# A change to a kernel

A Trainium2 kernel in Tile. Each change is traced through the code before it is run; then its result is given, and at the end why.

## The reference

~~~python
import numpy as np
import jax
import jax.numpy as jnp
def _softmax(x, axis=-1):
    return jax.nn.softmax(x, axis=axis)
def _gelu(x):
    return jax.nn.gelu(x, approximate=True)
def _silu(x):
    return jax.nn.silu(x)
def _sigmoid(x):
    return jax.nn.sigmoid(x)
def _layernorm(x, axis=-1, eps=1e-05):
    m = jnp.mean(x, axis=axis, keepdims=True)
    v = jnp.var(x, axis=axis, keepdims=True)
    return (x - m) / jnp.sqrt(v + eps)
def _scatter_add(tgt, idx, src, axis=0):
    return tgt.at[idx].add(src)
def _segment_sum(src, seg, n):
    return jax.ops.segment_sum(src, seg, n)
kernel_name = 'mk_gnn_ffn_d1_gnn_r8_3a3d5f'
def setup_inputs(seed: int=0):
    np.random.seed(seed)
    _w = jnp.asarray
    def _rec_inputs():
        import jax
        import jax.numpy as jnp
        _gk = jax.random.key(seed)
        x = -0.0003713 + 1 * jax.random.normal(jax.random.fold_in(_gk, 1), (6250, 256), jnp.float32)
        _s = jax.random.randint(jax.random.fold_in(_gk, 2), (50000,), 0, 6250, jnp.int32)
        _d = jax.random.randint(jax.random.fold_in(_gk, 3), (50000,), 0, 6250, jnp.int32)
        _loop = jnp.arange(6250, dtype=jnp.int32)
        src = jnp.concatenate([_s, _d, _loop])
        dst = jnp.concatenate([_d, _s, _loop])
        _o = jnp.argsort(dst, stable=True)
        src = src[_o]
        dst = dst[_o]
        return (x, src, dst)
    x, src, dst = _rec_inputs()
    def _L0_gnn_setup():
        import jax, jax.numpy as jnp
        import numpy as np
        N_NODES = 6250
        N_EDGES = 200000
        IN_FEATS = 256
        N_HIDDEN = 256
        key = jax.random.key(seed)
        k1, k2, k3, k4 = jax.random.split(key, 4)
        features = jax.random.normal(k1, (N_NODES, IN_FEATS), dtype=jnp.float32)
        edge_src = jax.random.randint(k2, (N_EDGES,), 0, N_NODES, dtype=jnp.int32)
        edge_dst = jax.random.randint(k3, (N_EDGES,), 0, N_NODES, dtype=jnp.int32)
        W = jax.random.normal(k4, (IN_FEATS, N_HIDDEN), dtype=jnp.float32) * (1.0 / np.sqrt(IN_FEATS))
        b = jnp.zeros((N_HIDDEN,), dtype=jnp.float32)
        return {'features': features, 'edge_src': edge_src, 'edge_dst': edge_dst, 'W': W, 'b': b}
    _L0_gnn_all = _L0_gnn_setup()
    _L0_gnn_in = {k: v for k, v in _L0_gnn_all.items() if k in ('W', 'b')}
    del _L0_gnn_all
    def _L0_ffn_setup():
        import jax, jax.numpy as jnp
        import numpy as np
        TOP_K = 2
        LN_EPS = 1e-05
        key = jax.random.key(seed)
        ks = jax.random.split(key, 8)
        B, S, D, E, H = (16, 1024, 256, 8, 1024)
        x = jax.random.normal(ks[0], (B, S, D), dtype=jnp.float32)
        Wr = jax.random.normal(ks[1], (D, E), dtype=jnp.float32) * 0.1
        br = jnp.zeros((E,), dtype=jnp.float32)
        ln_g = jnp.ones((E, D), dtype=jnp.float32)
        ln_b = jnp.zeros((E, D), dtype=jnp.float32)
        W1 = jax.random.normal(ks[2], (E, D, H), dtype=jnp.float32) * (1.0 / np.sqrt(D))
        b1 = jnp.zeros((E, H), dtype=jnp.float32)
        W2 = jax.random.normal(ks[3], (E, H, D), dtype=jnp.float32) * (1.0 / np.sqrt(H))
        b2 = jnp.zeros((E, D), dtype=jnp.float32)
        return {'x': x, 'Wr': Wr, 'br': br, 'ln_g': ln_g, 'ln_b': ln_b, 'W1': W1, 'b1': b1, 'W2': W2, 'b2': b2}
    _L0_ffn_all = _L0_ffn_setup()
    _L0_ffn_in = {k: v for k, v in _L0_ffn_all.items() if k in ('Wr', 'br', 'ln_g', 'ln_b', 'W1', 'b1', 'W2', 'b2')}
    del _L0_ffn_all
    return {'x': x, 'src': src, 'dst': dst, 'L0_gnn_W': _L0_gnn_in['W'], 'L0_gnn_b': _L0_gnn_in['b'], 'L0_ffn_Wr': _L0_ffn_in['Wr'], 'L0_ffn_br': _L0_ffn_in['br'], 'L0_ffn_ln_g': _L0_ffn_in['ln_g'], 'L0_ffn_ln_b': _L0_ffn_in['ln_b'], 'L0_ffn_W1': _L0_ffn_in['W1'], 'L0_ffn_b1': _L0_ffn_in['b1'], 'L0_ffn_W2': _L0_ffn_in['W2'], 'L0_ffn_b2': _L0_ffn_in['b2']}
def reference(x, src, dst, L0_gnn_W, L0_gnn_b, L0_ffn_Wr, L0_ffn_br, L0_ffn_ln_g, L0_ffn_ln_b, L0_ffn_W1, L0_ffn_b1, L0_ffn_W2, L0_ffn_b2):
    import jax
    import jax.numpy as jnp
    def _L0_gnn_ref(features, edge_src, edge_dst, W, b):
        import jax, jax.numpy as jnp
        import numpy as np
        N_NODES = 6250
        N_EDGES = 200000
        IN_FEATS = 256
        N_HIDDEN = 256
        ones = jnp.ones(edge_src.shape[0], dtype=features.dtype)
        out_deg = jax.ops.segment_sum(ones, edge_src, num_segments=N_NODES)
        in_deg = jax.ops.segment_sum(ones, edge_dst, num_segments=N_NODES)
        norm_src = jax.lax.rsqrt(jnp.maximum(out_deg, 1.0))
        norm_dst = jax.lax.rsqrt(jnp.maximum(in_deg, 1.0))
        xw = features @ W
        msg = xw[edge_src] * norm_src[edge_src][:, None]
        agg = jax.ops.segment_sum(msg, edge_dst, num_segments=N_NODES)
        h = agg * norm_dst[:, None] + b
        return jax.nn.relu(h)
    def _L0_ffn_ref(x, Wr, br, ln_g, ln_b, W1, b1, W2, b2):
        import jax, jax.numpy as jnp
        import numpy as np
        TOP_K = 2
        LN_EPS = 1e-05
        B, S, D = x.shape
        N = B * S
        xt = x.reshape(N, D)
        logits = xt @ Wr + br
        probs = jax.nn.softmax(logits, axis=-1)
        top_p, top_idx = jax.lax.top_k(probs, TOP_K)
        weights = top_p / top_p.sum(axis=-1, keepdims=True)
        mu = xt.mean(axis=-1, keepdims=True)
        var = ((xt - mu) ** 2).mean(axis=-1, keepdims=True)
        xn = (xt - mu) * jax.lax.rsqrt(var + LN_EPS)
        xe = xn[None, :, :] * ln_g[:, None, :] + ln_b[:, None, :]
        h = jax.nn.gelu(jnp.einsum('end,edh->enh', xe, W1) + b1[:, None, :], approximate=False)
        y = jnp.einsum('enh,ehd->end', h, W2) + b2[:, None, :]
        y_tok = jnp.transpose(y, (1, 0, 2))
        sel = jnp.take_along_axis(y_tok, top_idx[:, :, None], axis=1)
        out = (weights[:, :, None] * sel).sum(axis=1)
        return out.reshape(B, S, D)
    x = x + _L0_gnn_ref(_layernorm(x, axis=-1), src, dst, L0_gnn_W, L0_gnn_b)
    x = x + _L0_ffn_ref(_layernorm(x, axis=-1)[None], L0_ffn_Wr, L0_ffn_br, L0_ffn_ln_g, L0_ffn_ln_b, L0_ffn_W1, L0_ffn_b1, L0_ffn_W2, L0_ffn_b2)[0]
    return x
_drawn_inputs = setup_inputs
def setup_inputs(seed=0):
    import zlib
    import numpy as np
    out = dict(_drawn_inputs(seed))
    spreads = {'L0_gnn_b': (0.0, 0.1),
     'L0_ffn_br': (0.0, 0.1),
     'L0_ffn_ln_g': (1.0, 0.2),
     'L0_ffn_ln_b': (0.0, 0.1),
     'L0_ffn_b1': (0.0, 0.1),
     'L0_ffn_b2': (0.0, 0.1)}
    factors = {}
    for name, (base, spread) in spreads.items():
        noise = np.random.default_rng([zlib.crc32(name.encode()), seed]).standard_normal(out[name].shape)
        drawn = base * np.exp(spread * noise) if base else spread * noise
        out[name] = jnp.asarray(drawn.astype(out[name].dtype))
    for name, factor in factors.items():
        out[name] = (out[name] * factor).astype(out[name].dtype)
    return out
~~~

## The kernel

This version passes the check below. Parts that the changes do not touch are left out, as marked.

~~~python
from contextlib import ExitStack
from functools import partial
import concourse.bass as bass
import concourse.tile as tile
from concourse import mybir
from concourse._compat import with_exitstack
from concourse.masks import make_identity
F32 = mybir.dt.float32
BF16 = mybir.dt.bfloat16
I32 = mybir.dt.int32
AF = mybir.ActivationFunctionType
ALU = mybir.AluOpType
AX = mybir.AxisListType
PSUM = bass.MemoryType.PSUM
DRAM = bass.MemoryType.DRAM
P = 128
EPS = 1e-5
@with_exitstack
def gnn_then_moe(
    ctx: ExitStack,
    tc: tile.TileContext,
    x: bass.AP,
    src: bass.AP,
    dst: bass.AP,
    gnn_w: bass.AP,
    gnn_b: bass.AP,
    wr: bass.AP,
    br: bass.AP,
    wcat: bass.AP,
    out: bass.AP,
):
    nc = tc.nc
    N, D = x.shape
    NE = src.shape[0]
    E = wr.shape[1]
    KD = D // P
    WROW = wcat.shape[1]
    H = (WROW - 2 * KD - D) * P // (KD * P + D + 1)
    HC = H // P
    NT = -(-N // P)
    NPAD = NT * P
    LASTROWS = N - (NT - 1) * P
    GT = 7
    NG = NT // GT
    assert NT % GT == 0
    FULL = NE // P
    REST = NE - FULL * P
    NCH = FULL + (1 if REST else 0)
    CE = 14
    HALF = CE // 2
    BE = CE * P
    NBE = -(-NE // BE)
    LASTE = NE - (NBE - 1) * BE
    LASTC = -(-LASTE // P)
    NCOL = NBE * CE
    assert NBE <= P
    WIN = P
    NOWHERE = -1000000
    GC = 32
    LO = P
    NHI = NT
    NCP = -(-NCH // GC) * GC
    MW = D + 4
    NMSG = 42
    LEAD = 12
    BEHIND = 10
    TB = 256
    SB = TB // P
    NB = (2 * N + E * (TB - 1)) // TB
    GS = (5, 5, 5, 4, 4, 4, 4, 4, 4, 3, 3, 2, 2)
    assert sum(GS) == NT
    GMAX = max(GS)
    STEPN = BE * N / NE
    STEPN = int(STEPN * 16) / 16
    SLACK = 48.0
    CLOSE = []
    for t in range(NT):
        CLOSE.append(min(NBE - 1, max(0, -int(-((t + 1) * P + SLACK) // STEPN) - 1)))
    CLOSE[NT - 1] = NBE - 1
    for t in range(NT):
        for b in range(CLOSE[t] + 1, NBE):
            assert STEPN * b - SLACK >= (t + 1) * P or t == NT - 1
    SEGN, OVER = 1024, 256
    RING = SEGN + OVER
    NSEG = max(1, -(-(NPAD - OVER) // SEGN))
    def seg(b):
        return min(NSEG - 1, int(max(0.0, STEPN * b - SLACK) // SEGN))
    for t in range(NT):
        assert 0 <= t * P - SEGN * seg(CLOSE[t]) <= RING - P
    STEPS = []
    for g in range(len(GS) - 1):
        n = P * sum(GS[: g + 1])
        full = (2 * n - E * TB // 2 + TB // 4) / TB - 2 * (1 - n / N) - 0.25
        if 2 * n > E * TB * 5 / 4 - 1:
            full = max(full, E - 2)
        STEPS.append(max(0, int(full)) - sum(STEPS) if n > E * P else 0)
    n = P * sum(GS[:-1])
    SURE = min(sum(STEPS), max(0, (2 * n - E * (TB - 1)) // TB))
    STEPS.append(NB - SURE)
    LIKELY = -(-(2 * N + E * TB // 2) // TB) + 1 - sum(STEPS[:-1])
    PARTS = (LIKELY, 3, STEPS[-1] - LIKELY - 3)
    assert min(PARTS) > 0
    MMAX = max(STEPS)
    CAPR = -(-N // TB) * TB + TB
    BLANK = E * CAPR
    GONE = BLANK + TB
    NXS = GONE + 2 * P
    XW = D + 4
    OW2 = KD * H
    OB1 = OW2 + HC * D
    OG = OB1 + HC
    OB = OG + KD
    OB2 = OB + KD
    assert WROW == OB2 + D
    dram = ctx.enter_context(tc.tile_pool(name="dram", bufs=1, space=DRAM))
    const = ctx.enter_context(tc.tile_pool(name="const", bufs=1))
    route = ctx.enter_context(tc.tile_pool(name="route", bufs=1))
    ytab = dram.tile([NPAD, D], F32, name="ytab")
    ptab = dram.tile([NPAD, 3 * D], BF16, name="ptab")
    stray = dram.tile([NPAD + P, MW], F32, name="stray")
    strayT = dram.tile([P, KD + 1, NPAD], F32, name="strayT")
    xs = dram.tile([NXS, XW], F32, name="xs")
    ys = dram.tile([sum(STEPS[:-1]), P, SB, D], F32, name="ys")
    wr_sb = const.tile([P, KD, E], F32, name="wr_sb")
    gw_sb = const.tile([P, KD, D], F32, name="gw_sb")
    gb_sb = const.tile([P, D], F32, name="gb_sb")
    br_sb = const.tile([P, E], F32, name="br_sb")
    split = LASTROWS // 32 * 32
    msgp = ctx.enter_context(tc.tile_pool(name="msg", bufs=1))
    msgs = msgp.tile([P, NMSG * MW], F32, name="msgs")
    msg = [msgs[:, i * MW : (i + 1) * MW] for i in range(NMSG)]
    NPART = 3
    PW = NPART * D
    PWB = PW + 12
    NMSB = NMSG * MW * 2 // PWB
    msb = [msgs[:].bitcast(BF16)[:, i * PWB : (i + 1) * PWB] for i in range(NMSB)]
    SWITCH = 12 * CE
    assert SWITCH % NMSG == 0 and NMSB > LEAD + 2
    assert NMSG <= NCH - 1 and NMSG <= 2 * GC
    edges = ctx.enter_context(tc.tile_pool(name="edges", bufs=1))
    srcT = edges.tile([P, NCOL], I32, name="srcT")
    relT = edges.tile([P, NCOL], F32, name="relT")
    win_i = edges.tile([1, NBE], I32, name="win_i")
    iota_w = edges.tile([P, WIN], F32, name="iota_w")
    def rsqrt(pool, v, n, tag, eps=None):
        if eps is not None:
            w = pool.tile([P, n], F32, tag=tag + "_w", name=tag + "_w")
            nc.vector.tensor_scalar(w, v, eps, None, op0=ALU.add)
            v = w
        half = pool.tile([P, n], I32, tag=tag + "_i", name=tag + "_i")
        nc.vector.tensor_scalar(half, v.bitcast(I32), 1, None, op0=ALU.logical_shift_right)
        guess = pool.tile([P, n], I32, tag=tag + "_g", name=tag + "_g")
        nc.vector.tensor_scalar(guess, half, -1.0, 1597463007.0, op0=ALU.mult, op1=ALU.add)
        y = guess.bitcast(F32)
        a = pool.tile([P, n], F32, tag=tag + "_a", name=tag + "_a")
        r = pool.tile([P, n], F32, tag=tag + "_r", name=tag + "_r")
        hv = pool.tile([P, n], F32, tag=tag + "_h", name=tag + "_h")
        nc.vector.tensor_scalar(hv, v, -0.5, None, op0=ALU.mult)
        for _ in range(3):
            if n == 1:
                nc.vector.scalar_tensor_tensor(a, y, hv, y, op0=ALU.mult, op1=ALU.mult)
            else:
                nc.vector.tensor_tensor(a, y, y, ALU.mult)
                nc.vector.tensor_tensor(a, a, hv, ALU.mult)
            nc.vector.scalar_tensor_tensor(r, a, 1.5, y, op0=ALU.add, op1=ALU.mult)
            y = r
        return r
    early_stack = ExitStack()
    early = early_stack.enter_context(tc.tile_pool(name="early", bufs=1))
    xres = early.tile([P, NT, D], F32, name="xres")
    in_rows = {n: early.tile([NBE, BE], I32, name=f"{n}_rows") for n in ("src", "dst")}
    s_f, dst_f = (in_rows[n][:].bitcast(F32) for n in ("src", "dst"))
    inside = s_f
    flag_i = early.tile([1, 1], I32, name="flag_i")
    starts = list(range(0, NCP, GC))
    with tc.manual_schedule(), tc.tile_pool(
        name="hl", bufs=1
    ) as hl, tc.tile_pool(
        name="rows", bufs=1
    ) as rows, tc.tile_pool(
        name="s1o", bufs=2
    ) as s1o, tc.tile_pool(
        name="rowsp", bufs=2, space=PSUM
    ) as rowsp, tc.tile_pool(
        name="s1h", bufs=1, space=PSUM
    ) as s1h:
        flat = hl.tile([P, NCP], I32, name="src_flat")
        lo = hl.tile([P, NCP], BF16, name="src_lo")
        hi = hl.tile([P, NCP], BF16, name="src_hi")
        iota_lo = hl.tile([P, LO, GC], BF16, name="iota_lo")
        iota_hi = hl.tile([P, NHI, GC], BF16, name="iota_hi")
        zeros = const.tile([P, SB * XW], F32, name="zeros")
        if FULL < NCP:
            nc.vector.memset(flat[:, FULL:NCP], NPAD - 1)
        low = (NBE - 1) // 32 * 32
        nc.vector.memset(in_rows["src"][low:, :], 0)
        nc.vector.memset(in_rows["dst"][low:, :], NOWHERE)
        nc.vector.memset(xres[:, NT - 1, :], 0.0)
        nc.vector.memset(zeros, 0.0)
        first_i = rows.tile([NMSG, P], I32, name="first_i")
        nc.scalar.dma_start(first_i, src[: NMSG * P].rearrange("(c p) -> c p", p=P))
        nc.sync.dma_start(flat[:, :FULL], src[: FULL * P].rearrange("(p c) -> p c", p=P))
        if REST:
            nc.sync.dma_start(
                flat[:REST, FULL:NCH], src[FULL * P :].rearrange("(p c) -> p c", c=1)
            )
        for name, v in (("src", src), ("dst", dst)):
            for b0, b1 in ((0, 48), (48, NBE - 1)):
                nc.scalar.dma_start(
                    in_rows[name][b0:b1, :],
                    v[b0 * BE : b1 * BE].rearrange("(p c) -> p c", c=BE),
                )
            nc.scalar.dma_start(
                in_rows[name][NBE - 1 : NBE, :LASTE],
                v[(NBE - 1) * BE :].rearrange("(p c) -> p c", p=1),
            )
        for g in range(NG):
            t0, t1 = g * GT, min((g + 1) * GT, NT - 1)
            nc.sync.dma_start(
                xres[:, t0:t1, :],
                x[t0 * P : t1 * P, :].rearrange("(t p) d -> p t d", p=P),
            )
        for r0, r1 in ((0, split), (split, LASTROWS)):
            nc.sync.dma_start(
                xres[r0:r1, NT - 1, :], x[(NT - 1) * P + r0 : (NT - 1) * P + r1, :]
            )
        nc.sync.dma_start(gw_sb, gnn_w.rearrange("(k p) d -> p k d", p=P))
        nc.sync.dma_start(wr_sb, wr.rearrange("(k p) e -> p k e", p=P))
        nc.sync.dma_start(
            gb_sb, bass.AP(tensor=gnn_b.tensor, offset=gnn_b.offset, ap=[[0, P], [1, D]])
        )
        nc.sync.dma_start(
            br_sb, bass.AP(tensor=br.tensor, offset=br.offset, ap=[[0, P], [1, E]])
        )
        nc.sync.dma_start(
            xs[BLANK : BLANK + TB, :].rearrange("(p s) d -> p (s d)", p=P), zeros
        )
        sflat = strayT.rearrange("p k n -> p (k n)")
        whole = (KD + 1) * NPAD // 512 * 512
        nc.sync.dma_start(
            sflat[:, :whole].rearrange("p (a c) -> p a c", c=512),
            zeros[:, None, :512].to_broadcast([P, whole // 512, 512]),
        )
        if whole < (KD + 1) * NPAD:
            nc.sync.dma_start(sflat[:, whole:], zeros[:, : (KD + 1) * NPAD - whole])
        def steps_of(v, pattern, base=0, by=0):
            nc.gpsimd.iota(v, pattern=pattern, base=base, channel_multiplier=by,
                           allow_small_or_imprecise_dtypes=True)
        steps_of(iota_hi, [[1, NHI], [0, GC]])
        steps_of(iota_lo, [[1, LO], [0, GC]])
        ident = const.tile([P, P], F32, name="ident")
        make_identity(nc, ident)
        pcol = const.tile([P, 1], F32, name="pcol")
        steps_of(pcol, [[0, 1]], 0, 1)
        steps_of(iota_w, [[1, WIN]])
        for i in range(NMSG):
            nc.gpsimd.memset(msg[i][:, D : D + 1], 1.0)
        after = const.tile([P, P], F32, name="after")
        nc.gpsimd.memset(after, 1.0)
        nc.gpsimd.affine_select(
            out=after, in_=after, compare_op=ALU.is_gt, fill=0.0, base=0,
            pattern=[[1, P]], channel_multiplier=-1,
        )
        ones = const.tile([P, P], F32, name="ones")
        nc.gpsimd.memset(ones, 1.0)
        tok1 = const.tile([P, NT], F32, name="tok1")
        steps_of(tok1, [[P, NT]], 1, 1)
        order = const.tile([P, E], F32, name="order")
        steps_of(order, [[-1, E]], E)
        first_row = const.tile([P, E], F32, name="first_row")
        steps_of(first_row, [[CAPR, E]])
        step_no = const.tile([P, MMAX], F32, name="step_no")
        steps_of(step_no, [[1, MMAX]])
        first_f = rows.tile([NMSG, P], F32, name="first_f")
        nc.scalar.copy(first_f, first_i)
        ptF = rowsp.tile([P, 4, P], F32, tag="ptE", name="ptF")
        nc.tensor.transpose(ptF[:, 0, :NMSG], first_f, ident[:NMSG, :NMSG])
        firstT = rows.tile([P, NMSG], I32, name="firstT")
# ... lines 279 to 286 left out
        def digits(v, lo, hi, n):
            for op, by, to in ((ALU.bitwise_and, LO - 1, lo), (ALU.logical_shift_right, 7, hi)):
                part = rows.tile([P, NCP], I32, tag="part", name="part")[:, :n]
                nc.vector.tensor_scalar(part, v, by, None, op0=op)
                nc.vector.tensor_copy(to, part)
        digits(flat, lo, hi, NCP)
        hist = s1h.tile([P, NT], F32, name="hist")
        chunks = iter(starts)
        def counts(m):
            for _, c0 in zip(range(m), chunks):
                oh_hi = s1o.tile([P, NHI, GC], BF16, tag="oh_hi", name="oh_hi")
# ... lines 298 to 301 left out
                oh_lo = s1o.tile([P, LO, GC], BF16, tag="oh_lo", name="oh_lo")
# ... lines 303 to 312 left out
        sums = rows.tile([P, NT], F32, name="sums")
        mean_n = rows.tile([P, NT], F32, name="mean_n")
        sqs = rows.tile([P, NT], F32, name="sqs")
        junk = rows.tile([P, D], F32, name="junk")
        srcP = srcT.rearrange("p (b j) -> p j b", j=CE)
        relP = relT.rearrange("p (b j) -> p j b", j=CE)
        def turn(v, to, j0):
            m = min(4, CE - j0)
            pt = rowsp.tile([P, 4, P], F32, tag="ptE", name="ptE")
            for j in range(j0, j0 + m):
                nc.tensor.transpose(
                    pt[:, j - j0, :NBE], v[:, j * P : (j + 1) * P], ident[:NBE, :NBE]
                )
            nc.scalar.copy(to[:, j0 : j0 + m, :], pt[:, :m, :NBE])
        counts(5)
        ident_b = rows.tile([P, P], BF16, name="ident_b")
        nc.vector.tensor_copy(ident_b, ident)
        lo_e = rows.tile([P, NMSG], BF16, name="lo_e")
        hi_e = rows.tile([P, NMSG], BF16, name="hi_e")
        digits(firstT, lo_e, hi_e, NMSG)
        loT = rows.tile([P, NMSG, P], BF16, name="loT")
        ohe_hi = rows.tile([P, NMSG, NHI], BF16, name="ohe_hi")
        for c0 in range(0, NMSG, GC):
            n = min(GC, NMSG - c0)
            oh_lo = s1o.tile([P, LO, GC], BF16, tag="oh_lo", name="oh_lo")
# ... lines 338 to 345 left out
            for d0 in range(0, n, 4):
                m = min(4, n - d0)
                ptb = rowsp.tile([P, 4, P], BF16, tag="ptB", name="ptB")
# ... lines 349 to 352 left out
        late = rows.tile([NBE, 1], F32, name="late")
# ... lines 354 to 356 left out
        base = rows.tile([NBE, 1], F32, name="base")
# ... lines 358 to 363 left out
        top = rows.tile([NBE, 1], F32, name="top")
# ... lines 365 to 367 left out
        w_f = rows.tile([NBE, 1], F32, name="w_f")
        nc.vector.tensor_tensor(w_f, dst_f[:, 0:1], top, ALU.min)
        nc.vector.tensor_tensor(w_f, w_f, base, ALU.max)
        rel = rows.tile([NBE, BE], F32, name="rel")
# ... lines 372 to 377 left out
        win_f = rows.tile([NBE, 1], F32, name="win_f")
# ... lines 379 to 387 left out
        for n, one in enumerate(turns):
# ... lines 389 to 393 left out
            if n == 5:
                wrow = rowsp.tile([1, P], F32, tag="wrow", bufs=1, name="wrow")
                nc.tensor.transpose(wrow[:, :NBE], win_f, ident[:NBE, :NBE])
                within = rows.tile([NBE, 1], F32, name="within")
# ... lines 398 to 404 left out
                total = rowsp.tile([P, 1], F32, tag="total", bufs=1, name="total")
                nc.tensor.matmul(total, ones[:NBE, :], within, start=True, stop=True)
        nc.vector.tensor_copy(win_i, wrow[:, :NBE])
        flag_f = rows.tile([1, 1], F32, name="flag_f")
# ... lines 409 to 412 left out
        dump_xs = const.tile([P, 2], F32, name="dump_xs")
        dump_out = const.tile([P, 2], F32, name="dump_out")
        valid = const.tile([P, 1], F32, name="valid")
# ... lines 416 to 426 left out
        deg = rows.tile([P, NT], F32, name="deg")
        nc.vector.tensor_scalar(deg, hist, 1.0, None, op0=ALU.max)
        both = rows.tile([P, 2, NT], F32, name="both")
# ... lines 430 to 432 left out
        rest = rows.tile([P, 2, NT], F32, name="rest")
        parts = [rows.tile([P, 2, NT], BF16, name=f"part{q}") for q in range(3)]
# ... lines 435 to 457 left out
        PK = 5
        per_edge = rows.tile([P, NMSG, 2], F32, name="per_edge")
        for c0 in range(0, NMSG, PK):
            n = min(PK, NMSG - c0)
            pk = rowsp.tile([P, 4, P], F32, tag="ptE", name="pk").rearrange("p a b -> p (a b)")[
# ... lines 463 to 469 left out
            prod = rows.tile([P, PK, 2, NT], F32, tag="prod", name="prod", bufs=2)
# ... lines 471 to 485 left out
    with tc.If(n_stray > 0):
        with tc.tile_pool(name="sl", bufs=1) as sl, tc.tile_pool(
            name="slp", bufs=1, space=PSUM
        ) as slp:
            before = sl.tile([P, P], F32, name="before")
# ... lines 491 to 495 left out
            dump = sl.tile([P, 1], F32, name="dump")
# ... lines 497 to 502 left out
            mine = sl.tile([P, NCOL], F32, name="mine")
# ... lines 504 to 513 left out
            for j in range(CE):
                ptm = slp.tile([P, P], F32, tag="ptm", name="ptm")
# ... lines 516 to 519 left out
            whole_row = sl.tile([P, MW], F32, name="whole_row")
            nc.vector.memset(whole_row[:, D:], 1.0)
            with tc.For_i(0, NCOL, 1) as c:
                scol = sl.tile([P, 1], I32, name="scol")
                nc.vector.tensor_copy(scol, srcT[:, bass.ds(c, 1)])
                dcol = sl.tile([P, 1], F32, name="dcol")
                nc.vector.tensor_copy(dcol, mine[:, bass.ds(c, 1)])
                raw = sl.tile([P, D], F32, name="raw")
# ... lines 528 to 532 left out
                dT = slp.tile([P, P], F32, name="dT")
                nc.tensor.transpose(dT, dcol.to_broadcast([P, P]), ident)
                same = sl.tile([P, P], F32, name="same")
# ... lines 536 to 538 left out
                earlier = sl.tile([P, P], F32, name="earlier")
                dup = sl.tile([P, 1], F32, name="dup")
# ... lines 541 to 544 left out
                first = sl.tile([P, 1], F32, name="first")
                nc.vector.tensor_scalar(first, dup, 0.0, None, op0=ALU.is_equal)
                keep = sl.tile([P, 1], F32, name="keep")
# ... lines 548 to 550 left out
                to = sl.tile([P, 1], F32, name="to")
                nc.vector.tensor_tensor(to, dcol, dump, ALU.subtract)
                nc.vector.tensor_tensor(to, to, keep, ALU.mult)
                to_i = sl.tile([P, 1], I32, name="to_i")
                nc.vector.tensor_tensor(to_i, to, dump, ALU.add)
                ps = slp.tile([P, MW], F32, name="ps")
                nc.tensor.matmul(ps, same, whole_row, start=True, stop=True)
                sums = sl.tile([P, MW], F32, name="sums")
# ... lines 559 to 564 left out
            for t in range(NT):
                back = sl.tile([P, MW], F32, tag="back", name="back")
                nc.sync.dma_start(back, stray[t * P : (t + 1) * P, :])
                ptb = slp.tile([P, KD + 1, P], F32, tag="ptb", name="ptb")
# ... lines 569 to 573 left out
                turned = sl.tile([P, KD + 1, P], F32, tag="turned", name="turned")
# ... lines 575 to 577 left out
    ringp = ctx.enter_context(tc.tile_pool(name="ring", bufs=2))
    selp = ctx.enter_context(tc.tile_pool(name="sel", bufs=3))
    s3 = ctx.enter_context(tc.tile_pool(name="s3", bufs=2))
    r = ctx.enter_context(tc.tile_pool(name="r", bufs=1))
    fin = ctx.enter_context(tc.tile_pool(name="fin", bufs=2))
    fw = ctx.enter_context(tc.tile_pool(name="fw", bufs=2))
    fh = ctx.enter_context(tc.tile_pool(name="fh", bufs=1))
    mps = ctx.enter_context(tc.tile_pool(name="mps", bufs=2, space=PSUM))
    misc = ctx.enter_context(tc.tile_pool(name="misc", bufs=2, space=PSUM))
    ftp = ctx.enter_context(tc.tile_pool(name="ftp", bufs=1, space=PSUM))
    fhp = ctx.enter_context(tc.tile_pool(name="fhp", bufs=2, space=PSUM))
    fyp = ctx.enter_context(tc.tile_pool(name="fyp", bufs=1, space=PSUM))
    cv_stack = ExitStack()
    cv = cv_stack.enter_context(tc.tile_pool(name="cv", bufs=2))
# ... lines 592 to 598 left out
    cnt = [route.tile([P, E], F32, name=f"cnt{i}") for i in range(2)]
    gone_to = [route.tile([P, E], F32, name=f"gone_to{i}") for i in range(2)]
    left_i = route.tile([1, 1], I32, name="left_i")
    to_all = route.tile([P, SB * (sum(STEPS) + 1)], I32, name="to_all")
# ... lines 603 to 608 left out
    def register(engine, ap, top):
        _, (v,) = nc.values_load_multi_w_load_instructions(
            ap, engines=(engine,), min_val=0, max_val=top,
            skip_runtime_bounds_check_because="made from counts that stay in range",
            bass_reorder=False,
        )
        return v
    def psum():
        return misc.tile([P, 512], F32, tag="misc", name="misc")
    ring = {}
    def open_segment(s):
        v = ring[s] = ringp.tile([P, KD + 1, RING], F32, tag="ring", name="ring")
        n0 = SEGN * s + (OVER if s else 0)
        n1 = min(NPAD, SEGN * s + RING)
        nc.sync.dma_start(v[:, :, n0 - SEGN * s : n1 - SEGN * s], strayT[:, :, n0:n1])
    def finish(b, pm):
        s = seg(b)
        ag = s3.tile([P, D + 1], F32, tag="ag", name="ag")
# ... lines 627 to 652 left out
    def fetch_x(t):
        v = x_of[t] = s3.tile([P, D], F32, tag="x2", name="x2", bufs=17)
        if t < NT - 1:
            nc.sync.dma_start(v, x[t * P : (t + 1) * P, :])
        else:
            nc.vector.memset(v, 0.0)
            for r0, r1 in ((0, split), (split, LASTROWS)):
                nc.sync.dma_start(v[r0:r1, :], x[t * P + r0 : t * P + r1, :])
    def tile_sums(t, sums, c0):
        g, i = place[t]
        if i == 0:
            held[g] = s3.tile([P, GMAX, 2], F32, tag="mv1", name="mv1")
# ... lines 665 to 675 left out
        deg = s3.tile([P, 1], F32, tag="deg", name="deg")
        nc.vector.tensor_scalar(deg, pw[:, D : D + 1], 1.0, None, op0=ALU.max)
        nd = rsqrt(s3, deg, 1, "nd")
        h = s3.tile([P, D], F32, tag="h", name="h")
# ... lines 680 to 685 left out
        st = s3.tile([P, 6], F32, tag="bnst", name="bnst")
# ... lines 687 to 700 left out
    def running(bufs, first, n):
        a, d, i = first, 1, 0
        while d < n:
            b = bufs[i % 2]
            nc.vector.tensor_copy(b[:, :d], a[:, :d])
            nc.vector.tensor_tensor(b[:, d:n], a[:, d:n], a[:, : n - d], ALU.add)
            a, d, i = b, 2 * d, i + 1
        return a
    def route_group(g, t0, mv1):
# ... lines 710 to 715 left out
        rowt = s3.tile([P, GMAX, XW], F32, tag="rowt", name="rowt")
        mv2 = s3.tile([P, GMAX, 2], F32, tag="mv2", name="mv2")
        logits = r.tile([P, GMAX, E], F32, tag="logits", name="logits")[:, :n, :]
        turned = {}
        for q in range(n + 2):
            if q < n:
# ... lines 722 to 725 left out
                st = s3.tile([P, 6], F32, tag="bnst", name="bnst")
# ... lines 727 to 739 left out
            if 0 <= q - 1 < n:
# ... lines 741 to 744 left out
                turned[i] = s3.tile([P, KD, P], F32, tag="xtT", name="xtT", bufs=3)
# ... lines 746 to 748 left out
        shift = s3.tile([P, GMAX], F32, tag="shift", name="shift")[:, :n]
# ... lines 750 to 752 left out
        def lane(v):
            return v[:, :, None].to_broadcast([P, n, E])
        def small(name, w):
            return r.tile([P, w], F32, tag=f"{name}{w}", name=name)
        def wide(name, w=n):
            return r.tile([P, w, E], F32, tag=f"{name}{w}", name=name)
# ... lines 759 to 839 left out
        pos_i = s3.tile([P, 2 * GMAX], I32, tag="pos_i", name="pos_i")
        nc.vector.tensor_copy(pos_i[:, : 2 * n], pos)
        def send(s, i):
            j = s * n + i
            sc = nc.gpsimd.indirect_dma_start(
                out=xs,
                out_offset=bass.IndirectOffsetOnAxis(ap=pos_i[:, j : j + 1], axis=0),
                in_=rowt[:, i, :], in_offset=None,
            )
            for o in scatters + reads + fills:
                tc.declare_no_dep(sc.ins, o.ins, reason="rows of other tokens")
            scatters.append(sc)
        fills = []
        if last_group:
# ... lines 854 to 858 left out
            end_i = r.tile([1, E], I32, name="end_i")
# ... lines 860 to 879 left out
        fb_i = r.tile([P, E], I32, tag="fb_i", name="fb_i")
# ... lines 881 to 884 left out
        fb_j = r.tile([P, E], I32, tag="fb_j", name="fb_j")
# ... lines 886 to 915 left out
        code = s3.tile([P, MMAX], F32, tag="code", name="code", bufs=4)
# ... lines 917 to 935 left out
        row_i = s3.tile([1, MMAX], I32, tag="row_i", name="row_i", bufs=4)
# ... lines 937 to 941 left out
        wrow_i = s3.tile([1, MMAX], I32, tag="wrow_i", name="wrow_i", bufs=4)
# ... lines 943 to 952 left out
    def add_up(rows, to, pair):
        ad = nc.gpsimd.indirect_dma_start(
            out=out, out_offset=bass.IndirectOffsetOnAxis(ap=to, axis=0),
            in_=rows, in_offset=None, compute_op=ALU.add,
        )
        for o in pair:
            tc.declare_no_dep(ad.ins, o.ins, reason="a token is once in a block")
        pair.append(ad)
        adds.append(ad)
    def take_back(m):
        while len(back) < m and taken[0] < len(kept):
            n, to_i = kept[taken[0]]
            rows = [msg[(NCK + SB * taken[0] + s) % NMSG] for s in range(SB)]
            for s in range(SB):
                nc.sync.dma_start(rows[s][:, :D], ys[n, :, s, :])
            back.append((rows, to_i))
            taken[0] += 1
    def add_back():
        if back:
            rows, to_i = back.pop(0)
            pair = []
            for s in range(SB):
                add_up(rows[s][:, :D], to_i[:, s : s + 1], pair)
    taken = [0]
    def expert_steps(todo, forever):
        def load(batch, i):
            g, code, row_i, wrow_i = batch
            rv = register(mybir.EngineType.SP, row_i[0:1, i : i + 1], BLANK)
            xin = fin.tile([P, SB, XW], F32, tag="xin", name="xin")
            reads.append(nc.sync.dma_start(
                xin, xs[bass.ds(rv, TB), :].rearrange("(s p) d -> p s d", p=P)
            ))
            wv = register(mybir.EngineType.SP, wrow_i[0:1, i : i + 1], (E - 1) * P)
            w = wgt[0].tile([P, WROW], F32, tag="w", name="w")
            nc.sync.dma_start(w, wcat[bass.ds(wv, P), :])
            return w, xin, code[:, i : i + 1]
        def turn_in(step):
            w, xin, code = step
            pt = ftp.tile([P, KD, TB], F32, tag="ptf", name="ptf")
# ... lines 992 to 996 left out
            xeT = fw.tile([P, KD, TB], F32, tag="xeT", name="xeT")
# ... lines 998 to 1002 left out
            to = fin.tile([P, SB], F32, tag="to", name="to")
            nc.vector.scalar_tensor_tensor(
                to, xin[:, :, D], 0.0, dump_out, op0=ALU.is_equal, op1=ALU.mult
            )
            to_i = to_all[:, SB * counted[0] : SB * (counted[0] + 1)]
            counted[0] += 1
            nc.vector.scalar_tensor_tensor(
                to_i, xin[:, :, D], -1.0, to, op0=ALU.add, op1=ALU.add
            )
            gate = fin.tile([P, SB], F32, tag="gate", name="gate")
            is1 = fin.tile([P, SB], F32, tag="is1", name="is1")
            nc.vector.tensor_tensor(gate, xin[:, :, D + 1], xin[:, :, D + 2], ALU.subtract)
            nc.vector.scalar_tensor_tensor(
                is1, xin[:, :, D + 3], code, gate, op0=ALU.is_equal, op1=ALU.mult,
            )
            nc.vector.tensor_tensor(gate, is1, xin[:, :, D + 2], ALU.add)
            return w, xeT, to_i, gate
        def put_by():
            while stores:
                yo, to_i = stores.pop(0)
                n = len(kept)
                nc.sync.dma_start(ys[n], yo)
                kept.append((n, to_i))
        ahead = None
        while True:
            if ahead is None:
                put_by()
                while forever and not todo:
                    yield None
                if not todo:
                    return
                ahead = load(*todo.pop(0))
                yield 0.0, XIN_WAIT[0]
                ahead = turn_in(ahead)
                yield 1.0, 1
            w, xeT, to_i, gate = ahead
            ahead = load(*todo.pop(0)) if todo else None
            hT = fh.tile([P, HC, TB], F32, tag="hT", name="hT")
            for c0 in range(0, HC, 2):
                ph = fhp.tile([P, 2, TB], F32, tag="ph", name="ph")
                for c in (c0, c0 + 1):
                    for k in range(KD):
                        nc.tensor.matmul(
                            ph[:, c - c0, :], w[:, k * H + c * P : k * H + (c + 1) * P],
                            xeT[:, k, :], start=(k == 0), stop=(k == KD - 1),
                        )
                    if c == c0:
                        yield 0.88, 0
                if c0 == 2:
                    put_by()
                for c in (c0, c0 + 1):
                    nc.scalar.activation(
                        hT[:, c, :], ph[:, c - c0, :], AF.Gelu,
                        bias=w[:, OB1 + c : OB1 + c + 1],
                    )
                yield 0.88, 0
                if ahead is None and todo and c0 < HC // 2:
                    ahead = load(*todo.pop(0))
            py = fyp.tile([P, SB, D], F32, tag="py", name="py")
            for s in range(SB):
                for c in range(HC):
                    nc.tensor.matmul(
                        py[:, s, :], hT[:, c, s * P : (s + 1) * P],
                        w[:, OW2 + c * D : OW2 + (c + 1) * D],
                        start=(c == 0), stop=(c == HC - 1),
                    )
                    if c % 2:
                        yield 0.88, 0
                if s == 0 and ahead is not None:
                    ahead = turn_in(ahead)
                    yield 1.0, 0
            yb = fin.tile([P, SB, D], F32, tag="yb", name="yb", bufs=1)
            nc.vector.tensor_tensor(
                yb, py, w[:, None, OB2 : OB2 + D].to_broadcast([P, SB, D]), ALU.add
            )
            yo = fin.tile([P, SB, D], F32, tag="yo", name="yo", bufs=3)
            for s in range(SB):
                nc.vector.tensor_scalar(
                    yo[:, s, :], yb[:, s, :], gate[:, s : s + 1], None, op0=ALU.mult
                )
            done[0] += 1
            if deferring[0] and done[0] % 3 == 0:
                stores.append((yo, to_i))
            else:
                pair = []
                sums_out.extend(
                    (now[0] + BEHIND, partial(add_up, yo[:, s, :], to_i[:, s : s + 1], pair))
                    for s in range(SB)
                )
    now = [0]
    XIN_WAIT = [8]
    CHUNKS = [(b, j) for b in range(NBE) for j in range(CE if b < NBE - 1 else LASTC)]
    NCK = len(CHUNKS)
    first_of = {b: i for i, (b, j) in enumerate(CHUNKS) if j == 0}
    end_of = [first_of[b + 1] if b + 1 < NBE else NCK for b in range(NBE)]
    closing = {b: [t for t in range(NT) if CLOSE[t] == b] for b in range(NBE)}
    expect = [
        end_of[CLOSE[sum(GS[: g + 1]) - 1]] + 3 * GS[g] + LEAD + 16 for g in range(len(GS))
    ]
    oh_of = {}
    def gather(i):
        b, j = CHUNKS[i]
        c = b * CE + j
        if i < SWITCH:
            to, table = msg[i % NMSG][:, :D], ytab
        else:
            to, table = msb[(i - SWITCH) % NMSB][:, :PW], ptab
            if i < SWITCH + NMSB:
                nc.vector.memset(msb[i - SWITCH][:, PW : PW + 1], 1.0)
        nc.gpsimd.indirect_dma_start(
            out=to, out_offset=None, in_=table,
            in_offset=bass.IndirectOffsetOnAxis(ap=srcT[:, c : c + 1], axis=0),
        )
    def split_table():
        CV = 2
        def load(t0):
            m = min(CV, NT - t0)
            y = cv.tile([P, CV, D], F32, tag="y", name="y")
            nc.sync.dma_start(
                y[:, :m, :], ytab[t0 * P : (t0 + m) * P, :].rearrange("(t p) d -> p t d", p=P)
            )
            return m, y
        ahead = load(0)
        yield
        for t0 in range(0, NT, CV):
            m, y = ahead
            if t0 + CV < NT:
                ahead = load(t0 + CV)
            part = cv.tile([P, CV, NPART, D], BF16, tag="part", name="part")
            left = cv.tile([P, CV, D], F32, tag="left", name="left")
            nc.scalar.copy(part[:, :m, 0, :], y[:, :m, :])
            yield
            nc.vector.tensor_tensor(left[:, :m, :], y[:, :m, :], part[:, :m, 0, :], ALU.subtract)
            yield
            nc.scalar.copy(part[:, :m, 1, :], left[:, :m, :])
            yield
            nc.vector.tensor_tensor(
                part[:, :m, 2, :], left[:, :m, :], part[:, :m, 1, :], ALU.subtract
            )
            nc.sync.dma_start(
                ptab[t0 * P : (t0 + m) * P, :].rearrange("(t p) c -> p t c", p=P),
                part[:, :m].rearrange("p t q d -> p t (q d)"),
            )
            yield
    def one_hots(b, half):
        n = min(HALF, (CE if b < NBE - 1 else LASTC) - half * HALF)
        if n <= 0:
            return
        c = b * CE + half * HALF
        oh = selp.tile([P, HALF, WIN], F32, tag="oh", name="oh")[:]
        if b * CE >= SWITCH:
            oh = oh.bitcast(BF16)[:, :, :WIN]
        oh_of[b, half] = oh
        nc.vector.tensor_tensor(
            oh[:, :n, :], iota_w[:, None, :].to_broadcast([P, n, WIN]),
            relT[:, c : c + n, None].to_broadcast([P, n, WIN]), ALU.is_equal,
        )
    def run_side(limit):
        spent = 0.0
        while spent < limit:
            able = [t for t in side if t[0] <= now[0]]
            if not able:
                return
            task = min(able, key=lambda t: (t[1], t[0]))
            try:
                cost, wait = next(task[2])
                spent += cost
                task[0] = now[0] + wait
            except StopIteration:
                side.remove(task)
    todo = []
    work = expert_steps(todo, True)
    pace = {"at": 0, "credit": 0.0, "rate": 0.0, "idle": True}
    def run_steps(rate):
        pace["credit"] = min(pace["credit"] + rate, 2.0)
        while pace["credit"] > 0 and pace["at"] <= now[0]:
            took = next(work)
            pace["idle"] = took is None
            if took is None:
                pace["credit"] = 0.0
                return
            pace["credit"] -= took[0]
            pace["at"] = now[0] + took[1]
    splitting = split_table()
    open_segment(0)
    if NSEG > 1:
        open_segment(1)
    one_hots(0, 0)
    pm, later = None, []
    for i, (b, j) in enumerate(CHUNKS):
        now[0] = i
        if i + LEAD < NCK:
            if i + LEAD >= NMSG:
                gather(i + LEAD)
            for waiting in (rows_out, sums_out):
                if waiting and waiting[0][0] <= i:
                    waiting.pop(0)[1]()
                    break
        else:
            pool_stack.close()
            deferring[0] = False
            for _, one in rows_out + sums_out:
                one()
            rows_out.clear()
            sums_out.clear()
            take_back(4)
            if i in (NCK - 6, NCK - 12):
                add_back()
        if j == 0:
            pm = mps.tile([P, D + 1], F32, tag="pm", name="pm")
            for t in sum((closing.get(v, []) for v in ((0, 1, 2) if b == 0 else (b + 2,))), []):
                fetch_x(t)
        half = j // HALF
        oh, first, last = oh_of[b, half][:, j % HALF, :], j == 0, i + 1 == end_of[b]
        if i < SWITCH:
            nc.tensor.matmul(pm, oh, msg[i % NMSG][:, : D + 1], start=first, stop=last)
        else:
            part = msb[(i - SWITCH) % NMSB]
            nc.tensor.matmul(pm, oh, part[:, PW - D : PW + 1], start=first, stop=False)
            nc.tensor.matmul(pm[:, :D], oh, part[:, D : PW - D], start=False, stop=False)
            nc.tensor.matmul(pm[:, :D], oh, part[:, :D], start=False, stop=last)
        if splitting and i >= 20 and next(splitting, True):
            splitting = None
            cv_stack.close()
            wgt.append(ctx.enter_context(tc.tile_pool(name="wgt", bufs=2)))
            assert i < SWITCH - LEAD - 2
        if j % HALF == 0:
            nb, nh = (b, 1) if half == 0 else (b + 1, 0)
            if nb < NBE:
                one_hots(nb, nh)
        if i + 1 == end_of[b]:
            side.append([i + 1, 0, finish(b, pm)])
            if b + 1 < NBE and seg(b + 1) > seg(b) and seg(b + 1) + 1 < NSEG:
                later.append((i + CE, seg(b + 1) + 1))
        if later and later[0][0] <= i:
            open_segment(later.pop(0)[1])
        run_side(1.2)
        if batches:
            batch = batches.pop(0)
            g = batch[0]
            assert g < len(GS) - 1
            todo.extend((batch, n) for n in range(STEPS[g]))
            pace["rate"] = min(1.3, 15.5 * len(todo) / max(20, expect[g + 1] - i))
        run_steps(pace["rate"])
    pool_stack.close()
    XIN_WAIT[0] = 2
    final, beat = None, 0
    while side or todo or batches or not pace["idle"]:
        now[0] += 1
        run_side(1.2)
        if batches:
            batch = batches.pop(0)
            if batch[0] == len(GS) - 1:
                final = batch
                todo.extend((batch, n) for n in range(PARTS[0]))
            else:
                todo.extend((batch, n) for n in range(STEPS[batch[0]]))
        run_steps(0.9)
        for _, one in rows_out + sums_out:
            one()
        rows_out.clear()
        sums_out.clear()
        beat += 1
        take_back(4)
        if beat % 16 == 8:
            add_back()
    while back or taken[0] < len(kept):
        take_back(4)
        add_back()
    def last_steps(first, m):
        rest = [(final, n) for n in range(first, first + m)]
        for _ in expert_steps(rest, False):
            for _, one in sums_out:
                one()
            sums_out.clear()
        for _, one in sums_out:
            one()
        sums_out.clear()
    n_left = nc.values_load(left_i[0:1, 0:1], min_val=0, max_val=NB)
    with tc.If(n_left > PARTS[0]):
        last_steps(PARTS[0], PARTS[1])
        with tc.If(n_left > PARTS[0] + PARTS[1]):
            last_steps(PARTS[0] + PARTS[1], PARTS[2])
def _per_partition(a, np):
    e, n = a.shape
    return a.reshape(e, n // P, P).transpose(0, 2, 1)
def kernel(**inputs):
    import numpy as np
    import concourse.bacc as bacc
    from concourse.bass_utils import run_bass_kernel_spmd
    inp = {k: np.asarray(v) for k, v in inputs.items()}
    w1, w2 = inp["L0_ffn_W1"], inp["L0_ffn_W2"]
    E, D, H = w1.shape
    wcat = np.concatenate(
        [
            w1.reshape(E, D // P, P, H).transpose(0, 2, 1, 3).reshape(E, P, -1),
            w2.reshape(E, H // P, P, D).transpose(0, 2, 1, 3).reshape(E, P, -1),
            _per_partition(inp["L0_ffn_b1"], np),
            _per_partition(inp["L0_ffn_ln_g"], np),
            _per_partition(inp["L0_ffn_ln_b"], np),
            np.broadcast_to(inp["L0_ffn_b2"][:, None, :], (E, P, D)),
        ],
        axis=2,
    ).reshape(E * P, -1)
    feeds = {
        "x": inp["x"],
        "src": inp["src"],
        "dst": inp["dst"],
        "gnn_w": inp["L0_gnn_W"],
        "gnn_b": inp["L0_gnn_b"],
        "wr": inp["L0_ffn_Wr"],
        "br": inp["L0_ffn_br"],
        "wcat": wcat,
    }
    nc = bacc.Bacc("TRN2", target_bir_lowering=False, num_devices=1)
    arrays, args = {}, []
    for name, a in feeds.items():
        a = np.ascontiguousarray(a)
        arrays[f"in_{name}"] = a
        args.append(
            nc.dram_tensor(f"in_{name}", a.shape, mybir.dt.from_np(a.dtype), kind="ExternalInput").ap()
        )
    n, d = inp["x"].shape
    args.append(nc.dram_tensor("out_x", (n + 2 * P, d), F32, kind="ExternalOutput").ap())
    with tile.TileContext(nc) as tc:
        gnn_then_moe(tc, *args)
    res = run_bass_kernel_spmd(nc, [arrays], core_ids=[0])
    return res.results[0]["out_x"][:n]
~~~

## The check

Each version is built for the chip and then run in the instruction-level simulator with its race detector on. The run must end, and the outputs must be finite and agree with the reference within bounds. A version can fail by a data race, a semaphore race, a deadlock, NaN or inf, wrong values, a read of memory that it has not written, or a refusal by the build. The simulator fills memory that was never written with NaN and refuses most reads of bytes that still belong to an earlier tile. Tile gives a tile its slot at its first write; tiles of one tag take their slots in the order in which the code first writes them, while other ready work may be reordered; a deadlock over slots is found when the kernel is built. The race detector takes semaphore waits and drains, with what follows from them, as order. Queue order serves between TensorE's matmuls and transposes, except in the row-tile case below; on another engine it does not order a compute instruction's write after an earlier compute instruction's read, whatever the distance. It also counts as data races, when nothing orders them, two engines on one PSUM bank and 32-partition quadrant, reads included; two matmuls from different row tiles of one tiling mode into one bank and quadrant; and two Pool instructions in which different Q7 cores both read or both write the same 16 partitions, the cores being counted from each operand's start partition. A wait on an engine's compute instruction covers its earlier compute instructions. Most reads of SBUF or PSUM bytes last written under another tensor's name are refused, padding included.

## Change 1, to the kernel above

~~~diff
--- before.py
+++ after.py
@@ -62,7 +62,7 @@
     NCP = -(-NCH // GC) * GC
     MW = D + 4
     NMSG = 42
-    LEAD = 12
+    LEAD = 24
     BEHIND = 10
     TB = 256
     SB = TB // P
~~~

### Trace

1. One hunk: `LEAD = 12` becomes `LEAD = 24`. It feeds `assert ... NMSB > LEAD + 2`, `expect`, the gather index `i + LEAD`, the moment the `else` branch starts, and `assert i < SWITCH - LEAD - 2`. The memory concerned is `msgs`, seen as 42 fp32 slots `msg` and as bf16 slots `msb`. No tile, tag or PSUM bank changes size.

2. Sizes. D=256, so MW=260 and a `msg` slot is 1040 bytes. PWB=3*256+12=780, so an `msb` slot is 1560 bytes. NMSB=42*260*2//780=28, and 28 > 26 holds. SWITCH=168. NE=106250 gives NBE=60, LASTE=522, LASTC=5, NCK=59*14+5=831.

3. Does the table split end in time? `split_table` yields 1+25*4=101 times for NT=49. `next` starts at i=20, so the 102nd call, at i=121, returns True. The assert wants 121 < 142, and it holds. The first `ptab` gather comes at i=144, after the last `ptab` store in the code.

4. Is a `msg` slot refilled too soon? The first loop gather is chunk 42 at i=18, into slot 0, read by the matmul of i=0. In general the gather at i refills the slot of chunk i-18. The last fp32 gather, chunk 167 at i=143, refills slot 41, last used by chunk 125. Each earlier read precedes the write in program order, from which Tile makes its waits.

5. Does the changeover overlap unread fp32 slots? Gather 168+k is issued at i=144+k and covers `msg` slots up to ceil(1.5(k+1))-1. The reader of slot m is chunk 126+m. For k=0, m=1 was read at i=127, before 144. For k=27, m=41 was read at i=167, before 171. The `msb[...]` memset of 1.0 lies in the same bytes. Nothing is lost here.

6. Steady bf16 state: the gather at i writes the slot of chunk i+24-28=i-4. At i=400 that is chunk 396, whose matmuls are already emitted. Four slots remain free.

7. The tail. The `else` starts at i=831-24=807, and there `take_back(4)` runs before the matmul of chunk 807. Are its rows free? `rows = [msg[(NCK + SB * taken[0] + s) % NMSG] ...]` gives 831%42=33, so the first pair is `msg[33]` and `msg[34]`. Their data bytes are 34320..35343 and 35360..36383.

8. Chunks pending at i=807 are 807..830. Chunk 807 sits in `msb[(807-168)%28]`=`msb[23]`, bytes 35880..37439. Pending slots are 23..27 and 0..18. `msg[34]` overlaps `msb[23]` over 35880..36383, which is most of its first bf16 part. The next pairs, `msg[35]`..`msg[40]`, reach byte 42623 and cover slots 23 to 27, chunks 807 to 811.

9. With LEAD=12 the branch began at i=819, pending slots 7..18, so slots 22..27 were free. The new lead removes that separation.

10. Is `kept` non-empty by then? `CLOSE[9]`=12, so group 1 is complete near chunk 182 and STEPS[1]=6. One expert step costs about 16 credits, so many have finished by 807, and every third goes to `stores` while `deferring[0]` is set. Its initial value is left out, but `deferring[0] = False` in the tail and the whole `ys` path show it on. `put_by` fills `kept` at `c0 == 2`. The tail therefore has rows to load.

11. Is this a race? `nc.sync.dma_start(rows[s][:, :D], ys[...])` precedes the matmul in program order and touches the same tile `msgs`. Tile orders gather, then reload, then matmul. The order is enforced and the content is wrong. The bytes are written, and under the same tensor name, so no stale-tile refusal follows.

12. What does the matmul read? `part[:, :D]` now holds fp32 expert outputs seen as bf16. Every other element is the low half of an fp32 number, an essentially arbitrary 16-bit pattern; about 1 in 256 has an all-ones exponent. The 126 low halves in 128 partitions give roughly 60 inf or NaN in chunk 807 alone. The one-hot matmul multiplies them by 0 as well, giving NaN down those columns of `pm`, which `finish` (partly left out) passes to the node sums.

13. Other places: counts, expert_steps, finish, tile_sums and turn_in are partly left out, and so is what `pool_stack` holds; its earlier close is unresolved. `expect` only alters pace.

14. Weighing: the overwrite of unread message slots follows from program order on any schedule. It first shows as NaN or inf, with huge finite values beside it; plain wrong values are second. Forecast: non-finite numbers.

Verdict before the run: it produces NaN or inf (chance of passing: 4 in 100).

### Result

The version produced NaN or inf.

~~~text
NonfiniteError: msgs_76 has 55 nan elements, 0.16719357976653695%
~~~

## Trying a fix

Steps 7 to 9 found this. The 55 nan at 0.1672% of `msgs_76` are out of 32896 elements, 128 partitions by 257: the `part[:, PW - D : PW + 1]` operand, which `msg[35]` covers in `msb[23]`. The reload must wait until chunks 807 to 811 are read.

~~~diff
--- before.py
+++ after.py
@@ -1206,5 +1206,6 @@
             rows_out.clear()
             sums_out.clear()
-            take_back(4)
+            if i >= NCK - 12:
+                take_back(4)
             if i in (NCK - 6, NCK - 12):
                 add_back()
~~~

Reloads now start at i=819, when pending chunks lie in `msb[7]` to `msb[18]`, bytes 10920 to 29639. At most six pairs load before the loop ends, into `msg[33]` to `msg[41]` and `msg[0]` to `msg[2]`, all outside that range. `LEAD = 24` stays, and no tile grows. The remaining risk is the altered `expect` pace or the earlier flush at i=807 meeting left-out lines; the build already accepted both, so a pass is likely. Chance of passing: 88 in 100.

The patched version passed the check.

The run confirms that with reloads held to the last 12 chunks the check passes at `LEAD = 24`; it was not run on a chip. The patch cures the fault and gives up only reloads at i=807 to 818. "The reload must wait" is too strong: `msg[29]` to `msg[33]` were free at i=807, enough for two pairs. No other printed place needs the mend.

## Why change 1 failed

The rule comes from the code: `take_back` may reuse `msgs` only where no gathered chunk is still unread. With `LEAD = 12` the `else` branch itself opened at i=819, so the choice of rows from `msg[33]` on was safe without any condition of its own.

A chip would be harmed: Tile's order puts the reload before the matmul, so the matmul multiplies the wrong data. Not run on a chip.

The trace in hindsight. Steps 7 and 8 decided it, and the recount agrees.

Step 12, "The 126 low halves", counts only the third matmul's operand `part[:, :D]` under `msg[34]`. The first matmul reads 257 columns under `msg[35]`, with 129 low halves.

Step 6, "Four slots remain free": after the gather, chunks i..i+24 occupy 25 of 28 slots, leaving 3.

Step 10, "about 16 credits": the printed yields sum to 16 × 0.88 + 1 = 15.08. That step inferred the initial `deferring[0]`, whose line is left out. The patch only holds back reloads at i=807 to 818, which do nothing while `kept` is empty, so its pass shows that `kept` was filled by then.

The patched version keeps the earlier `pool_stack.close()` at i=807 and passes, so the doubt of step 13 did not lead to a fault.

To carry over. When a prefetch distance also sets when a tail phase starts, list the slots still unread at that new start, in bytes, and compare them with every buffer the tail reuses under another view.
